# Wider PE passes in the LoRA kernel: one concatenated W/Ws/Wn weight tensor for the bank 5 products, hi and lo of x streamed together in low_rank with a new DVE fold step, and a changed ScalarE order in one batch

A Trainium2 kernel in raw Bass, reviewed for correctness before it was run.

## The reference

~~~python
import numpy as np
import jax
import jax.numpy as jnp
def _softmax(x, axis=-1):
    return jax.nn.softmax(x, axis=axis)
def _gelu(x):
    return jax.nn.gelu(x, approximate=True)
def _silu(x):
    return jax.nn.silu(x)
def _sigmoid(x):
    return jax.nn.sigmoid(x)
def _layernorm(x, axis=-1, eps=1e-05):
    m = jnp.mean(x, axis=axis, keepdims=True)
    v = jnp.var(x, axis=axis, keepdims=True)
    return (x - m) / jnp.sqrt(v + eps)
def _scatter_add(tgt, idx, src, axis=0):
    return tgt.at[idx].add(src)
def _segment_sum(src, seg, n):
    return jax.ops.segment_sum(src, seg, n)
kernel_name = 'mk_cond_resid_d2_seqx_r4_ffe75e'
def setup_inputs(seed: int=0):
    np.random.seed(seed)
    _w = jnp.asarray
    def _rec_inputs():
        import jax
        import jax.numpy as jnp
        _rk = jax.random.key(seed)
        x = -0.000125 + 0.9999 * jax.random.normal(jax.random.fold_in(_rk, 1), (8, 256, 1024), jnp.float32)
        _lenS = 256 - jax.random.randint(jax.random.fold_in(_rk, 7), (8,), 0, max(1, 256 // 4) + 1, jnp.int32)
        _lenS2 = 256 - jax.random.randint(jax.random.fold_in(_rk, 8), (8,), 0, max(1, 256 // 4) + 1, jnp.int32)
        itok_B_0_2 = jax.random.randint(jax.random.fold_in(_rk, 11), (8,), 0, 3, jnp.int32)
        itok_B_0_23 = jax.random.randint(jax.random.fold_in(_rk, 12), (8,), 0, 24, jnp.int32)
        return (x, itok_B_0_2, itok_B_0_23)
    x, itok_B_0_2, itok_B_0_23 = _rec_inputs()
    def _L0_cond_setup():
        import jax, jax.numpy as jnp
        import numpy as np
        B, S, D_IN, D_OUT = (4, 512, 1024, 1024)
        R, NUM_LABELERS = (32, 5)
        LORA_SCALING = 16 / 32
        key = jax.random.key(seed)
        k1, k2, k3, k4, k5 = jax.random.split(key, 5)
        x = jax.random.normal(k1, (B, S, D_IN), dtype=jnp.float32)
        labeler_index = jax.random.randint(k2, (B,), 0, NUM_LABELERS, dtype=jnp.int64)
        W = jax.random.normal(k3, (D_OUT, D_IN), dtype=jnp.float32) * 0.02
        lora_A = jax.random.normal(k4, (NUM_LABELERS, D_IN, R), dtype=jnp.float32) * 0.02
        lora_B_w = jax.random.normal(k5, (D_OUT, R), dtype=jnp.float32) * 0.02
        return {'x': x, 'labeler_index': labeler_index, 'W': W, 'lora_A': lora_A, 'lora_B_w': lora_B_w}
    _L0_cond_all = _L0_cond_setup()
    _L0_cond_in = {k: v for k, v in _L0_cond_all.items() if k in ('W', 'lora_A', 'lora_B_w')}
    del _L0_cond_all
    def _L1_cond_setup():
        import jax, jax.numpy as jnp
        import numpy as np
        R = 16
        ALPHA = 32
        SCALING = ALPHA / R
        SLOTS = 32
        IN_F = 1024
        OUT_F = 1024
        B, T = (8, 256)
        key = jax.random.key(seed)
        k1, k2, k3, k4, k5, k6 = jax.random.split(key, 6)
        x = jax.random.normal(k1, (B, T, IN_F), dtype=jnp.float32)
        adapter_mapping = jax.random.randint(k2, (B,), 0, SLOTS, dtype=jnp.int32)
        W = jax.random.normal(k3, (OUT_F, IN_F), dtype=jnp.float32) * 0.02
        b = jax.random.normal(k4, (OUT_F,), dtype=jnp.float32) * 0.02
        lora_As = jax.random.normal(k5, (SLOTS, IN_F, R), dtype=jnp.float32) * 0.02
        lora_Bs = jax.random.normal(k6, (SLOTS, R, OUT_F), dtype=jnp.float32) * 0.02
        return {'x': x, 'adapter_mapping': adapter_mapping, 'W': W, 'b': b, 'lora_As': lora_As, 'lora_Bs': lora_Bs}
    _L1_cond_all = _L1_cond_setup()
    _L1_cond_in = {k: v for k, v in _L1_cond_all.items() if k in ('W', 'b', 'lora_As', 'lora_Bs')}
    del _L1_cond_all
    return {'x': x, 'itok_B_0_2': itok_B_0_2, 'itok_B_0_23': itok_B_0_23, 'L0_cond_W': _L0_cond_in['W'], 'L0_cond_lora_A': _L0_cond_in['lora_A'], 'L0_cond_lora_B_w': _L0_cond_in['lora_B_w'], 'L1_cond_W': _L1_cond_in['W'], 'L1_cond_b': _L1_cond_in['b'], 'L1_cond_lora_As': _L1_cond_in['lora_As'], 'L1_cond_lora_Bs': _L1_cond_in['lora_Bs']}
def reference(x, itok_B_0_2, itok_B_0_23, L0_cond_W, L0_cond_lora_A, L0_cond_lora_B_w, L1_cond_W, L1_cond_b, L1_cond_lora_As, L1_cond_lora_Bs):
    import jax
    import jax.numpy as jnp
    def _L0_cond_ref(x, labeler_index, W, lora_A, lora_B_w):
        import jax, jax.numpy as jnp
        import numpy as np
        B, S, D_IN, D_OUT = (4, 512, 1024, 1024)
        R, NUM_LABELERS = (32, 5)
        LORA_SCALING = 16 / 32
        base = jnp.einsum('bsi,oi->bso', x, W)
        labelers_A = lora_A[labeler_index]
        low = jnp.einsum('bsi,bir->bsr', x, labelers_A)
        delta = jnp.einsum('bsr,or->bso', low, lora_B_w) * LORA_SCALING
        return base + delta
    def _L1_cond_ref(x, adapter_mapping, W, b, lora_As, lora_Bs):
        import jax, jax.numpy as jnp
        import numpy as np
        R = 16
        ALPHA = 32
        SCALING = ALPHA / R
        SLOTS = 32
        IN_F = 1024
        OUT_F = 1024
        B, T = (8, 256)
        base_out = jnp.einsum('bti,oi->bto', x, W) + b
        A = lora_As[adapter_mapping]
        Bm = lora_Bs[adapter_mapping]
        lora_h = jnp.einsum('bti,bir->btr', x, A)
        lora_out = jnp.einsum('btr,bro->bto', lora_h, Bm)
        return base_out + lora_out * SCALING
    x = x + _L0_cond_ref(x, itok_B_0_2, L0_cond_W, L0_cond_lora_A, L0_cond_lora_B_w)
    x = x + _L1_cond_ref(x, itok_B_0_23, L1_cond_W, L1_cond_b, L1_cond_lora_As, L1_cond_lora_Bs)
    return x
_drawn_inputs = setup_inputs
def setup_inputs(seed=0):
    import zlib
    import numpy as np
    out = dict(_drawn_inputs(seed))
    spreads = {}
    factors = {'L1_cond_b': 5.047}
    for name, (base, spread) in spreads.items():
        noise = np.random.default_rng([zlib.crc32(name.encode()), seed]).standard_normal(out[name].shape)
        drawn = base * np.exp(spread * noise) if base else spread * noise
        out[name] = jnp.asarray(drawn.astype(out[name].dtype))
    for name, factor in factors.items():
        out[name] = (out[name] * factor).astype(out[name].dtype)
    return out
~~~

## The kernel before

This version passed the check below.

Parts that the change does not touch are left out, as marked.

~~~python
from contextlib import ExitStack
import concourse.bass as bass
from concourse import mybir
ACT = mybir.ActivationFunctionType
ALU = mybir.AluOpType
BF16 = mybir.dt.bfloat16
F32 = mybir.dt.float32
F32R = mybir.dt.float32r
B, T, D, RA, RB, NL, NS = 8, 256, 1024, 32, 16, 5, 32
S0, S1 = 0.5, 2.0
K = D // 128
H = K // 2
U = RA + RB
NWARM = 7
class Order:
    def __init__(self, names):
        self.names = list(names)
        self.at = {n: i + 1 for i, n in enumerate(self.names)}
        assert len(self.at) == len(self.names)
PIECES = [(0, 256), (256, 512)]
def loads():
    out = []
# ... lines 23 to 30 left out
def lora_kernel(nc, xT, w0, w1T, la, lb, las, lbs, bias, i0, i1, out):
# ... lines 32 to 51 left out
    act_prog += h([("B21", 0, 1)]) + [("HP", 1)]
    dve_prog += [("HP", 0)] + l_([("B21", 0, 1)]) + [("LP", 0), ("LP", 1)]
    for k in range(1, H):
        act_prog += h([("B21", k, k + 1), ("A12", k, k + 1)])
        if k == H - 1:
            dve_prog += [("I", "B11", 0), ("I", "A11", 0)]
        dve_prog += l_([("B21", k, k + 1), ("A12", k, k + 1)])
    for k in range(H):
        act_prog += h([("B11", k, k + 1), ("A11", k, k + 1)])
        if k + 1 < H:
            dve_prog += [("I", "B11", k + 1), ("I", "A11", k + 1)]
        dve_prog += l_([("B11", k, k + 1), ("A11", k, k + 1)])
    act_prog += [("WH",), ("MZ", 0), ("MZ", 1), ("MZ", 2), ("MZ", 3), ("A1H",), ("WN",)]
    dve_prog += [("WL",)]
    for k in range(H):
# ... lines 67 to 69 left out
        if k == 0:
            dve_prog += [("A1L",)]
        dve_prog += [("S4", k), ("T4", k)] + l_([("S2", k, k + 1), ("T2", k, k + 1)])
        if k == 1:
            dve_prog += [("M11", i) for i in range(H)]
            act_prog += [("GTS", 0), ("T0",), ("BC",), ("BT", 0)]
    for k in range(H):
        act_prog += h([("T1", k, k + 1), ("S1", k, k + 1)])
        dve_prog += l_([("T1", k, k + 1), ("S1", k, k + 1)])
    dve_prog += [("T3", k) for k in range(H)] + [("A1D",), ("WS",)]
    for k in range(H):
        act_prog += h([("S3", k, k + 1)]) + ([("T1",)] if k == 0 else []) + h([("T3", k, k + 1)])
        dve_prog += l_([("S3", k, k + 1), ("T3", k, k + 1)])
        if k in (0, 1):
            act_prog += [("U2s", 2 * k), ("U2s", 2 * k + 1)]
    act_prog += h(two("A22")) + [("A1DH",), ("WSH",), ("P5s", 0), ("P5s", 1)] + h([("B22", 0, 2)])
    act_prog += [("P5s", 2), ("P5s", 3)] + h([("B22", 2, 4)])
    dve_prog += l_(two("A22")) + [("A1DL",), ("WSL",)] + l_(two("B22"))
    dve_prog += [("BR", 0), ("TT",), ("TU",), ("TM",)]
    act_prog += h(two("M11")) + [("TMH",), ("B1H",)] + h(two("S4") + two("T4")) + [("BQ", 0, q) for q in (1, 2, 3)]
    dve_prog += l_(two("M11")) + [("TML",), ("B1L",)] + [("M22", i) for i in range(H)] + l_(two("S4") + two("T4"))
    act_prog += h([("M22", 0, 2)]) + [("BT", 1)] + h([("M22", 2, 4)]) + [("GTS", 1)] + [("BQ", 1, q) for q in (1, 2, 3)]
    dve_prog += l_([("M22", 0, 2)]) + [("BR", 1)] + l_([("M22", 2, 4)]) + [("RG", g, c) for c in range(2) for g in range(2)]
    act_prog += [("xH", 0, 0)] + [("GR", j) for j in range(2)] + [("BH",), ("xH", 0, 1), ("aH", 0), ("gH", 0), ("RH", 0)]
    act_prog += [("RC", 0, g) for g in range(4)]
    dve_prog += [("xL", 0, 0), ("M12", 0), ("xL", 0, 1), ("SA", 0, 1), ("aL", 0), ("SA", 0, 3), ("gL", 0), ("BL",)]
    for i in range(H):
        dve_prog += ([("M12", i)] if i > 0 else []) + ([("SA", 0, 2)] if i == 0 else [("SA", 0, 4)] if i == 1 else l_([("V1", i - 2, i - 1)]))
        dve_prog += [("V1", i), ("V3", i)] + ([("RL", 0)] if i == 1 else [])
        act_prog += h([("V1", i, i + 1)])
        act_prog += h([("M21", 0, 1)] if i == 1 else [("M21", 1, 2), ("M21", 2, 3)] if i == 2 else [])
    act_prog += [("SH", 0, 1)] + h([("V3", 0, 2)]) + [("SH", 0, 2)] + h(two("V2")) + h([("V3", 2, 4)])
    dve_prog += l_([("V1", 2, 3)]) + [("SL", 0, 1)] + l_([("V1", 3, 4), ("V3", 0, 2)]) + [("SL", 0, 2)] + l_(two("V2"))
    act_prog += [("SH", 0, 3), ("SH", 0, 4), ("E1", 0)] + h([("M21", 3, 4)]) + [("UH", 0), ("E2", 0)]
    dve_prog += l_([("V3", 2, 4)]) + [("SL", 0, 3), ("SL", 0, 4)] + l_(one("M21")) + [("V4", i) for i in range(H)]
    dve_prog += [("UT", 0), ("U2", 0), ("UL", 0)] + l_([("V4", 0, 2)])
    act_prog += h(two("V4")) + [("xH", 1, 0), ("E3", 0), ("aH", 1), ("gH", 1), ("xH", 1, 1)]
    dve_prog += [("C22a", 0)] + [("UC", 0, g) for g in range(4)] + l_([("V4", 2, 4)]) + [("xL", 1, 0), ("xL", 1, 1)]
    dve_prog += [("aL", 1), ("gL", 1), ("C11", 0), ("C22b", 0), ("C12", 0)]
    act_prog += [("SH", 1, n) for n in range(1, 5)] + [("E4", 0), ("UH", 1), ("E1", 1), ("RH", 1)]
    dve_prog += [("SL", 1, n) for n in range(1, 5)] + [("UT", 1), ("U2", 1), ("UL", 1), ("RL", 1)]
    dve_prog += [("UC", 1, g) for g in range(4)]
    for b in range(1, B):
        more = b + 1 < B
        act_prog += [("E1", b)] if b > 1 else []
        act_prog += [("RC", b, g) for g in range(4)]
        if more:
            act_prog += [("aH", b + 1), ("gH", b + 1), ("xH", b + 1, 0), ("E2", b), ("xH", b + 1, 1)]
            dve_prog += [("aL", b + 1), ("gL", b + 1), ("xL", b + 1, 0), ("xL", b + 1, 1)]
        else:
            act_prog.append(("E2", b))
        act_prog.append(("E3", b))
        dve_prog.append(("C22a", b))
        if more:
            act_prog += [("UH", b + 1)] + [("SH", b + 1, n) for n in range(1, 5)]
            dve_prog += [("UT", b + 1), ("U2", b + 1), ("UL", b + 1)]
        dve_prog += [("C11", b), ("C22b", b)]
        if more:
            dve_prog += [("SL", b + 1, n) for n in range(1, 4)]
        act_prog.append(("E4", b))
        dve_prog.append(("C12", b))
        if more:
            act_prog.append(("RH", b + 1))
            dve_prog += [("SL", b + 1, 4), ("RL", b + 1)] + [("UC", b + 1, g) for g in range(4)]
    act_at, dve_at = Order(act_prog).at, Order(dve_prog).at
    H_at = {(n[1], k): v for n, v in act_at.items() if n[0] == "H" for k in range(n[2], n[3])}
    L_at = {(n[1], k): v for n, v in dve_at.items() if n[0] == "L" for k in range(n[2], n[3])}
    H_at["A12", 0], L_at["A12", 0] = act_at["HP", 1], dve_at["LP", 1]
    XBANK, ZBANK, YBANK, DBANK, UBANK = (5, 1), 6, 7, 0, 4
    ctx = ExitStack()
    with ctx:
        sem = lambda n: ctx.enter_context(nc.semaphore(n))
        base = -(-nc.sbuf_base // 64) * 64
        arena = ctx.enter_context(nc.sbuf_tensor("arena", [128, (nc.sbuf_usable_end - base) // 4 - 16], F32))
        def at(name, shape, dt, offset):
            return nc.alloc_sbuf_tensor_at(name, [128] + shape, dt, offset=base + offset)
        oR = {q: 8192 * n for n, q in enumerate(("A11", "B12", "A21", "A22", "B11", "B22", "A12", "B21"))}
        raw = {q: at("r" + q, [H, 512], F32, o) for q, o in oR.items()}
        oS = {s: 65536 + 16384 * n for n, s in enumerate("abcdef")}
        slots = {s: at("s" + s, [2, H, 512], F32R, o) for s, o in oS.items()}
        low = {s: at("low" + s, [H, 512], F32, oS[s] + 8192) for s in "ef"}
        oQ = 65536 + 6 * 16384
        assert base + oQ + 48952 <= nc.sbuf_usable_end - 64
        MM11 = at("MM11", [2, H, 512], F32R, oR["A11"])
        MM21 = at("MM21", [2, H, 512], F32R, oR["A12"])
        SH = at("SH", [4, 2, H, 128], F32R, oS["e"])
        zo = [at(f"zo{n}", [512], F32, oR["A21"] + 2048 * i) for i, n in enumerate(("11", "12", "22", "21"))]
        Rg = at("Rg", [2, D], F32, oR["B11"])
        G = at("G", [K, B * RB], F32, oR["B22"])
        R = at("R", [D], F32R, oR["B22"] + 4096)
        ones = at("ones", [T], F32, oR["B22"] + 4096)
        M11 = at("M11", [H, 512], F32, oQ)
        warm = at("warm", [512], BF16, oQ)
        scrap = at("scrap", [16], F32, oQ + 1024)
        A1 = at("A1", [2, K, B * RB], F32R, oQ + 8192)
        A1d = at("A1d", [2, H, B * RB], F32R, oQ + 16384)
        B1 = at("B1", [2, D], F32R, oQ + 20480)
        gts = at("gts", [D], F32, oQ + 28672)
        rawB1 = at("rawB1", [D], F32, oR["B11"])
        W = at("W", [K, 96], F32R, oQ + 32768)
        Ws = at("Ws", [H, 96], F32R, oQ + 35840)
        Wn = at("Wn", [H, 96], F32R, oQ + 37376)
        rawA1 = at("rawA1", [B, K, RB], F32, oQ + 38912)
        Brep = at("Brep", [D], F32, oQ + 38912)
        Tm = at("Tm", [B, RA], F32, oQ + 43008)
        THL = at("THL", [2, B, RA], F32R, oQ + 44032)
        rawB0 = at("rawB0", [K, RA], F32, oQ + 44032)
        Bh = at("Bh", [512], F32, oQ + 20480)
        t0 = at("t0", [256], F32, oQ + 43008)
        t1 = at("t1", [2, 128], F32, oQ + 30720)
        Tt = at("Tt", [RA], F32, oQ + 48704)
        Bt = at("Bt", [512], F32, oQ + 46080)
        ident = at("ident", [128], F32, oQ + 48128)
        mask = at("mask", [B], F32, oQ + 48640)
        mk = at("mk", [1], F32, oQ + 48832)
        braw = at("braw", [D], F32, oR["B21"])
        bhl = at("bhl", [2, D], F32R, oR["A12"])
        xraw = at("xraw", [K, T], F32, oQ + 8192)
        X1 = at("X1", [2, H, T], F32R, oQ + 16384)
        X2 = [at("X20", [2, H, T], F32R, oQ + 24576), at("X21", [2, H, T], F32R, oQ)]
        slot = at("slot", [K, 128], F32R, oQ + 32768)
        STA = [at(f"STA{i}", [T], F32R, oQ + 36864 + 1536 * i) for i in range(2)]
        STC = [at(f"STC{i}", [128], F32R, oQ + 37888 + 1536 * i) for i in range(2)]
        RC = at("RC", [512], F32R, oQ + 39936)
        Rraw = at("Rraw", [D], F32, oQ + 42496)
        rawA0 = at("rawA0", [K, RA], F32, oQ + 46592)
        tmp = at("tmp", [T], F32, oQ + 47616)
        HOME = {"A12": "b", "B21": "d", "A11": "a", "B11": "c", "S2": "e", "T2": "f", "S3": "a", "T3": "f", "S1": "c",
                "A22": "d", "B22": "e", "T1": "b", "S4": "a", "T4": "b", "M22": "c", "V1": "f", "V2": "b", "V3": "a",
                "V4": "d"}
        FROM = {"S3": "A11", "T3": "B12", "S1": "A21", "T1": "B11", "S4": "A12", "T4": "B21", "M22": "A22", "V3": "A21",
                "V4": "A22"}
        def home(q):
            return {"M11": MM11, "M21": MM21}[q] if q in ("M11", "M21") else slots[HOME[q]]
        def source(q, lo, hi):
            if q in ("S2", "V1"):
                return low["e" if q == "S2" else "f"][:, lo:hi, :]
            if q == "T2":
                return low["f"][:, lo:hi, :]
            if q in ("M11", "V2"):
                return M11[:, lo:hi, :]
            if q == "M21":
                return bank[lo][:, :].unsqueeze(1)
            return raw[FROM.get(q, q)][:, lo:hi, :]
        bank = [ctx.enter_context(nc.psum_tensor(f"bank{i}", [128, 512], F32)) for i in range(8)]
        s_pe, s_act, s_dve = sem("s_pe"), sem("s_act"), sem("s_dve")
# ... lines 216 to 231 left out
        def _(eng):
# ... lines 233 to 243 left out
            eng.memset(Ws[:, :, 0:RA].bitcast(F32), 0.0)
            eng.memset(W[:, :, 0:RA].bitcast(F32), 0.0).then_inc(s_pool, 1)
            eng.memset(mk[:, :], -1.0).then_inc(s_pool, 1)
            eng.wait_ge(s_pool, pool_at["mka"])
# ... lines 248 to 255 left out
            for b in range(B):
                eng.dma_start(rawA1[:, b, :, :], las[bass.ds(ia1[b], 1), :, :, :].rearrange(
                    "o p k r -> p (o k) r")).then_inc(d_A1, 16)
            def add(name, k, o, i):
                eng.dma_start(o, i, accum_op=ALU.add).then_inc(d_sum[name, k], 16)
            for k in range(H):
                if k > 1:
# ... lines 263 to 272 left out
            def load_v(b):
                if b >= 1:
                    eng.wait_ge(s_dve, dve_at["RL", b - 1])
                    eng.wait_ge(s_act, act_at["RC", b - 1, 3])
                for o in (96, 112):
# ... lines 278 to 284 left out
            for op in pool_prog[10:]:
# ... lines 286 to 317 left out
                ins.then_inc(s_pool, 1)
        def xhl(b, half, p, k, c):
            return (X1 if half == 0 else X2[b % 2])[:, p, k, c]
        def s_raw(n):
# ... lines 322 to 324 left out
        def _(eng):
# ... lines 326 to 345 left out
            def load_x(b):
                if b >= 1:
                    eng.wait_ge(s_dve, dve_at["SL", b - 1, 4])
                else:
                    eng.wait_ge(s_pe, pe_at["GTa",])
                eng.dma_start(xraw[:, :, :], xT[b]).then_inc(d_x, 16)
            def load_r(b):
                g, q = divmod(b, 4)
                if b >= 1:
                    eng.wait_ge(s_dve, dve_at["RL", b - 1])
                else:
                    eng.wait_ge(s_dve, dve_at["RG", 1, 1])
# ... lines 358 to 398 left out
        def _(eng):
# ... lines 400 to 419 left out
            def wait_home(q, lo, hi):
# ... lines 421 to 423 left out
                if q in last:
                    eng.wait_ge(s_pe, pe_at[last[q]])
                elif q == "M11":
                    eng.wait_ge(s_dve, max(L_at["S3", k] for k in range(lo, hi)))
# ... lines 428 to 430 left out
            for op in act_prog:
# ... lines 432 to 529 left out
                elif k == "xH":
# ... lines 531 to 536 left out
                    elif b == 1:
                        eng.wait_ge(s_dve, dve_at["V4", H - 1])
                    else:
                        eng.wait_ge(s_pe, pe_at["P4", b - 2])
                    ins = copy(xhl(b, h, 0, slice(0, H), slice(0, T)), xraw[:, H * h:H * (h + 1), :])
                elif k == "aH":
                    b = op[1]
                    eng.wait_ge(d_a0, 16 * (b + 1))
                    if b == 0:
                        eng.wait_ge(s_pool, pool_at["slot"])
                    else:
                        eng.wait_ge(s_pe, pe_at["U", b - 1])
# ... lines 549 to 581 left out
        def _(eng):
            def rest(o, i, h):
                return eng.tensor_tensor(o, i, h.bitcast(F32), ALU.subtract)
            for op in dve_prog:
# ... lines 586 to 705 left out
                elif k == "TM":
                    eng.wait_ge(s_dve, dve_at["TU",])
                    eng.wait_ge(s_pool, pool_at["mask"])
                    ins = eng.tensor_tensor(Tm[:, :, :], Tt[:, :].unsqueeze(1).to_broadcast([128, B, RA]),
                                            mask[:, :].unsqueeze(2).to_broadcast([128, B, RA]), ALU.mult)
                elif k == "TML":
                    eng.wait_ge(s_act, act_at["TMH",])
                    ins = rest(THL[:, 1, :, :], Tm[:, :, :], THL[:, 0, :, :])
                elif k == "BR":
                    c = op[1]
                    eng.wait_ge(s_act, act_at["BT", c])
                    if c == 0:
                        eng.wait_ge(s_dve, dve_at["A1DL",])
                        eng.tensor_tensor(Brep[0:32, 0:512], Bh[0:32, :], Bt[0:32, :], ALU.add).then_inc(s_dve, 1)
                        continue
                    ins = eng.scalar_tensor_tensor(out=Brep[0:32, 512 * c:512 * (c + 1)], in0=bank[5][0:32, :],
                                                   scalar=S0, in1=Bt[0:32, :], op0=ALU.mult, op1=ALU.add)
                elif k == "RG":
                    _, g, c = op
                    eng.wait_ge(s_pe, pe_at["TB", g, c])
                    eng.wait_ge(s_act, act_at["BQ", c, 3])
                    ins = eng.tensor_tensor(Rg[:, g, 512 * c:512 * (c + 1)], bank[4 + 2 * g + c][:, :],
                                            Brep[:, 512 * c:512 * (c + 1)], ALU.add)
                elif k == "RL":
                    eng.wait_ge(s_act, act_at["RH", op[1]])
                    eng.wait_ge(s_pool, pool_at["mkc"])
                    ins = eng.scalar_tensor_tensor(out=R[64:128, :], in0=R[64:128, :].bitcast(F32), scalar=mk[64:128, 0:1],
                                                   in1=Rraw[64:128, :], op0=ALU.mult, op1=ALU.add)
                elif k == "BL":
                    eng.wait_ge(s_act, act_at["BH",])
                    ins = rest(bhl[0:1, 1, :], braw[0:1, :], bhl[0:1, 0, :])
                elif k == "xL":
                    _, b, h = op
                    eng.wait_ge(s_act, act_at["xH", b, h])
                    a = slice(0, H), slice(0, T)
                    ins = rest(xhl(b, h, 1, *a), xraw[:, H * h:H * (h + 1), :], xhl(b, h, 0, *a))
                elif k == "SA":
                    n = op[2]
                    xa1, xa2, xb1, xb2 = x_quarters()
                    eng.wait_ge(s_dve, dve_at[{1: ("xL", 0, 1), 3: ("SA", 0, 1), 2: ("SA", 0, 3), 4: ("SA", 0, 2)}[n]])
                    o, i0_, i1_, f = {1: (xb2, xb1, xb2, ALU.add), 3: (xb1, xa1, xb1, ALU.subtract),
                                      2: (xa1, xb2, xa1, ALU.subtract), 4: (xa2, xa2, xa1, ALU.subtract)}[n]
                    ins = eng.tensor_tensor(o, i0_, i1_, f)
                elif k == "SL":
                    _, b, n = op
                    eng.wait_ge(s_act, act_at["SH", b, n])
                    ins = rest(SH[:, n - 1, 1, :, :], s_raw(n), SH[:, n - 1, 0, :, :])
                elif k == "aL":
                    eng.wait_ge(s_act, act_at["aH", op[1]])
                    ins = rest(slot[:, :, RA:2 * RA], rawA0[:, :, :], slot[:, :, 0:RA])
                elif k == "gL":
                    b = op[1]
                    eng.wait_ge(s_act, act_at["gH", b])
                    ins = rest(slot[:, :, 64:64 + RB], G[:, :, RB * b:RB * (b + 1)], slot[:, :, 96:96 + RB])
                elif k == "UT":
                    eng.wait_ge(s_act, act_at["UH", op[1]])
                    ins = rest(tmp[:, :], bank[UBANK][:, 0:T], STA[op[1] % 2][:, :])
                elif k == "U2":
                    b = op[1]
                    eng.wait_ge(s_dve, dve_at["UT", b])
                    ins = eng.tensor_copy(STA[b % 2][64:96, :], bank[UBANK][0:RA, 0:T])
                elif k == "UL":
                    b = op[1]
                    eng.wait_ge(s_dve, dve_at["UT", b])
                    ins = eng.tensor_tensor(STA[b % 2][32:64, :], bank[UBANK][32:64, 0:T], tmp[0:RA, :], ALU.add)
                elif k == "UC":
                    _, b, g = op
                    eng.wait_ge(s_dve, dve_at["UT", b])
                    if b < 2:
                        eng.wait_ge(d_one, 128)
                    t = slice(128 * (g // 2), 128 * (g // 2 + 1))
                    ins = eng.tensor_tensor(STC[b % 2][32 * g:32 * g + RB, :], bank[UBANK][64:64 + RB, t],
                                            tmp[96:96 + RB, t], ALU.add)
                elif k in ("C11", "C22a", "C22b", "C12"):
                    b = op[1]
                    z, bk, n = {"C11": (0, ZBANK, "R"), "C22a": (2, YBANK, "P5"), "C22b": (2, DBANK, "R"),
                                "C12": (1, YBANK, "P3" if b else "R")}[k]
                    eng.wait_ge(s_pe, pe_at[n, b])
                    if k == "C22b":
                        eng.wait_ge(s_dve, dve_at["C22a", b])
                    else:
                        eng.wait_ge(s_act, act_at[("E1", "E2", "E3")[z], b])
                    ins = eng.tensor_tensor(zo[z][:, :], bank[bk][:, :], zo[z][:, :], ALU.add)
                ins.then_inc(s_dve, 1)
        @block.tensor
        def _(eng):
            mm = eng.matmul
            signals = []
            def done(ins, *name):
                signals.append(name)
                ins.then_inc(s_pe, 1)
            eng.wait_ge(s_dve, dve_at["WM",])
            for _ in range(NWARM):
                mm(bank[3][:, :], warm[:, 0:128], warm[:, :], start=True, stop=True)
            cols = lambda i: slice(128 * i, 128 * (i + 1))
            PASSES = ((0, 0), (0, 1), (1, 0))
            def by_rows(name, first, a, b, banks, start):
                sa, sb = home(a), home(b)
                for k in range(H):
                    pieces = (a, k) == ("A12", 0)
                    eng.wait_ge(s_act, H_at[b, k])
                    if not pieces:
                        eng.wait_ge(s_act, H_at[a, k])
                    for i in range(H):
                        bk = bank[banks + i]
                        if k == 0 and first is not None:
                            eng.wait_ge(*first[i])
                        if pieces and i == 0:
                            eng.wait_ge(s_dve, dve_at["HP", 0])
                        elif pieces and i == 2:
                            eng.wait_ge(s_act, act_at["HP", 1])
                        mm(bk[:, :], sa[:, 0, k, cols(i)], sb[:, 0, k, :], start=(start and k == 0), stop=False,
                           skip_group_check=True)
                        if i == 0:
                            eng.wait_ge(s_dve, L_at[b, k])
                        mm(bk[:, :], sa[:, 0, k, cols(i)], sb[:, 1, k, :], start=False, stop=False, skip_group_check=True)
                        if pieces and i % 2 == 0:
                            eng.wait_ge(s_dve, dve_at["LP", i // 2])
                        elif i == 0:
                            eng.wait_ge(s_dve, L_at[a, k])
                        ins = mm(bk[:, :], sa[:, 1, k, cols(i)], sb[:, 0, k, :], start=False, stop=(k == H - 1),
                                 skip_group_check=True)
                        if k == H - 1:
                            done(ins, name, i)
            def by_columns(name, first, a, b, banks, start):
                sa, sb = home(a), home(b)
                for i in range(H):
                    first(i)
                    for n, (x, y) in enumerate(PASSES):
                        for k in range(H):
                            if i == 0 and n == 0:
                                eng.wait_ge(s_act, max(H_at[a, k], H_at[b, k]))
                            elif i == 0 and n == 1:
                                eng.wait_ge(s_dve, L_at[b, k])
                            elif i == 0:
                                eng.wait_ge(s_dve, L_at[a, k])
                            ins = mm(bank[banks + i][:, :], sa[:, x, k, cols(i)], sb[:, y, k, :],
                                     start=(start and n == 0 and k == 0), stop=(n == 2 and k == H - 1),
                                     skip_group_check=True)
                    done(ins, name, i)
            by_rows("m2", None, "A12", "B21", H, True)
            by_rows("m1", None, "A11", "B11", 0, True)
            eng.wait_ge(s_act, act_at["A1H",])
            eng.wait_ge(s_dve, dve_at["A1L",])
            eng.wait_ge(s_act, act_at["MZ", 0])
            for n, (x, y) in enumerate(PASSES):
                for m in range(K):
                    q = slots["a"] if m < H else slots["b"]
                    ins = mm(bank[4][:, :], A1[:, x, m, :], q[:, y, m % H, :],
                             start=(n == 0 and m == 0), stop=(n == 2 and m == K - 1))
            done(ins, "GT", 0)
            eng.wait_ge(s_act, act_at["MZ", 2])
            eng.wait_ge(s_dve, dve_at["WL",])
            for m in range(K):
                ins = mm(bank[6][0:2 * RA, 0:256], W[:, m, RA:3 * RA], A1[:, :, m, :], start=(m == 0), stop=(m == K - 1))
            done(ins, "T")
            eng.wait_ge(s_act, act_at["MZ", 1])
            for m in range(K):
                q = slots["c"] if m < H else slots["d"]
                mm(bank[5][0:64, :], W[:, m, RA:3 * RA], q[:, 0, m % H, :], start=(m == 0), stop=False)
                ins = mm(bank[5][0:64, :], W[:, m, 0:2 * RA], q[:, 1, m % H, :], start=False, stop=(m == K - 1))
            done(ins, "BP", 0)
            by_rows("m6", [(s_dve, dve_at["M11", i]) for i in range(H)], "S2", "T2", 0, False)
            eng.wait_ge(s_act, act_at["T0",])
            for y in range(2):
                ins = eng.transpose(bank[6][:, 128 * y:128 * (y + 1)], t0[:, 128 * y:128 * (y + 1)], ident[:, :])
            done(ins, "TT")
            by_rows("m5", [(s_act, act_at[n]) for n in (("GTS", 0), ("BT", 0), ("T1",), ("MZ", 3))], "S1", "T1", H, True)
            by_rows("m7", [(s_act, act_at["U2s", i]) for i in range(H)], "S3", "T3", 0, False)
            def second_gt(halves):
                for m0 in halves:
                    for n, (x, y) in enumerate(PASSES):
                        for m in range(m0, m0 + H):
                            w, q = (A1[:, x, m, :], slots["c"]) if m < H else (A1d[:, x, m - H, :], slots["d"])
                            ins = mm(bank[7][:, :], w, q[:, y, m % H, :], start=(n == 0 and m == 0),
                                     stop=(n == 2 and m == K - 1), skip_group_check=True)
                return ins
            eng.wait_ge(s_act, act_at["P5s", 3])
            eng.wait_ge(s_dve, L_at["S1", H - 1])
            done(second_gt([0]), "GTa")
            eng.wait_ge(s_dve, max(dve_at["WSL",], L_at["B22", H - 1]))
            eng.wait_ge(s_act, act_at["P5s", 1])
            eng.wait_ge(s_act, act_at["WN",])
            for m in range(K):
                w, q = (Ws, slots["e"]) if m < H else (Wn, slots["f"])
                mm(bank[5][0:64, :], w[:, m % H, RA:3 * RA], q[:, 0, m % H, :], start=(m == 0), stop=False)
                ins = mm(bank[5][0:64, :], w[:, m % H, 0:2 * RA], q[:, 1, m % H, :], start=False, stop=(m == K - 1))
            done(ins, "BP", 1)
            eng.wait_ge(s_act, act_at["A1DH",])
            eng.wait_ge(s_dve, max(dve_at["A1DL",], L_at["A22", H - 1]))
            done(second_gt([H]), "GT", 1)
            eng.wait_ge(s_dve, max(dve_at["TML",], dve_at["B1L",]))
            for c in range(2):
                if c == 0:
                    eng.wait_ge(s_act, max(act_at["P5s", 0], act_at["P5s", 2]))
                else:
                    eng.wait_ge(s_dve, dve_at["BR", 1])
                    eng.wait_ge(s_act, act_at["GTS", 1])
                for n, (x, y) in enumerate(((0, 1), (1, 0), (0, 0))):
                    for g in range(2):
                        r = slice(64 * g, 64 * (g + 1))
                        ins = mm(bank[4 + 2 * g + c][:, :], THL[r, x, 4 * g:4 * g + 4, :].rearrange("p b r -> p (b r)"),
                                 B1[r, y, 512 * c:512 * (c + 1)], start=(n == 0), stop=(n == 2))
                        if n == 2:
                            done(ins, "TB", g, c)
# ... lines 911 to 916 left out
                        ins = eng.transpose(bank[6 + j][:, 128 * n:128 * (n + 1)], gts[:, 128 * i:128 * (i + 1)], ident[:, :])
                    done(ins, "TR", j)
            def third(i):
                if i == 1:
                    transposes()
                eng.wait_ge(s_dve, dve_at["RG", *divmod(i, 2)])
                if i >= 2:
                    eng.wait_ge(s_act, act_at["GR", i - 2])
            by_columns("m3", third, "S4", "B22", H, True)
            by_columns("m4", lambda i: eng.wait_ge(s_dve, dve_at["M22", i]), "A22", "T4", 0, False)
            TA, TB_ = slice(0, 128), slice(128, 256)
            def low_rank(b):
                eng.wait_ge(s_dve, dve_at["xL", b, 1])
                eng.wait_ge(s_dve, dve_at["gL", b])
                if b == 0:
                    eng.wait_ge(s_dve, dve_at["M12", UBANK - H])
                else:
                    eng.wait_ge(s_dve, dve_at["UC", b - 1, 3])
                for p in range(2):
                    for k in range(K):
                        ins = mm(bank[UBANK][:, 0:T], slot[:, k, :], xhl(b, k // H, p, k % H, slice(0, T)),
                                 start=(p == 0 and k == 0), stop=(p == 1 and k == K - 1))
                done(ins, "U", b)
            def product(bk, x, m, start, lead=None, stop=True, passes=range(3)):
                for n in passes:
                    px, pm = ((1, 0), (0, 1), (0, 0))[n]
                    for k in range(H):
                        if lead is not None:
                            lead(n, k)
                        ins = mm(bk[:, :], x(px, k), m(pm, k), start=(start and n == 0 and k == 0),
                                 stop=(stop and n == 2 and k == H - 1), skip_group_check=True)
                return ins
            def delta(bk, b, tok, j, start=False):
                c = slice(512 * j, 512 * (j + 1))
                return mm(bk[:, :], STA[b % 2][:, tok], R[:, c], start=start, stop=True, skip_group_check=True)
            low_rank(0)
            for b in range(B):
                bX, bZ, bY, bD = bank[XBANK[b % 2]], bank[ZBANK], bank[YBANK], bank[DBANK]
                xa1, xb1 = (lambda p, k, t=t: xhl(b, 0, p, k, t) for t in (TA, TB_))
                xa2, xb2 = (lambda p, k, t=t: xhl(b, 1, p, k, t) for t in (TA, TB_))
                s = {n: (lambda p, k, n=n: SH[:, n - 1, p, k, :]) for n in range(1, 5)}
                m_ = lambda q: (lambda p, k: home(q)[:, p, k, :])
                def made(q):
                    if b > 0:
                        return None
                    def lead(p, k):
                        if p == 0:
                            eng.wait_ge(s_act, H_at[q, k])
                        elif p == 1:
                            eng.wait_ge(s_dve, L_at[q, k])
                    return lead
                for step in batch_steps(b):
                    if step == "P1":
# ... lines 970 to 973 left out
                        else:
                            eng.wait_ge(s_dve, dve_at["V4", XBANK[1]])
                        ins = product(bX, xa1, m_("M11"), True, made("M11"))
                    elif step == "P2a":
                        eng.wait_ge(s_dve, dve_at[("C11", b - 1) if b >= 1 else ("M12", ZBANK - H)])
                        product(bZ, xa2, m_("M21"), True, made("M21"), stop=False, passes=(0,))
                        continue
                    elif step == "P2":
                        if b >= 1:
                            eng.wait_ge(s_dve, dve_at["C11", b - 1])
                        product(bZ, xa2, m_("M21"), True, made("M21"), stop=False, passes=range("P2a" in batch_steps(b), 3))
                        eng.wait_ge(s_dve, dve_at["UL", b])
                        eng.wait_ge(s_dve, dve_at["RL", b])
                        ins = delta(bZ, b, TA, 0)
                    elif step == "P6":
                        eng.wait_ge(s_act, act_at["E1", b])
                        eng.wait_ge(s_dve, dve_at["SL", b, 2])
                        ins = product(bX, s[2], m_("V2"), False, made("V2"))
                    elif step == "P5":
                        if b >= 1:
                            eng.wait_ge(s_dve, dve_at["C12", b - 1])
                        else:
                            eng.wait_ge(s_dve, dve_at["M12", YBANK - H])
                        eng.wait_ge(s_dve, dve_at["SL", b, 1])
                        ins = product(bY, s[1], m_("V1"), True, made("V1"))
                    elif step == "P7":
                        eng.wait_ge(s_act, act_at["E2", b])
                        eng.wait_ge(s_dve, dve_at["SL", b, 3])
                        ins = product(bX, s[3], m_("V3"), False, made("V3"))
                    elif step == "D":
                        if b >= 1:
                            eng.wait_ge(s_dve, dve_at["C22b", b - 1])
                        else:
                            eng.wait_ge(s_dve, dve_at["V4", DBANK])
                        ins = delta(bD, b, TB_, 1, start=True)
                    elif step == "U":
# ... lines 1010 to 1019 left out
                    elif step == "P3":
                        eng.wait_ge(s_dve, dve_at["C22a", b])
                        eng.wait_ge(s_dve, dve_at["SL", b, 4])
                        product(bY, s[4], m_("M22"), False, made("M22"), stop=False)
                        ins = delta(bY, b, TA, 1)
# ... lines 1025 to 1030 left out
_INS = ["xT", "w0", "w1T", "la", "lb", "las", "lbs", "bias", "i0", "i1"]
def kernel(**inputs):
# ... lines 1033 to 1050 left out
    args = [nc.dram_tensor(n, arrays[n].shape, mybir.dt.from_np(arrays[n].dtype), kind="ExternalInput").ap()
            for n in _INS]
    out = nc.dram_tensor("out", (B * T, D), F32, kind="ExternalOutput").ap()
# ... lines 1054 to 1057 left out
~~~

## The change

The change cuts and regularises TensorE instructions. `low_rank` now streams both halves of the split x in one 512-column matmul per k. The hi product lands in columns 0:T of the U bank and the lo product in T:2T, and a new DVE step `UX` folds the second half into the residual `tmp`. The weights `W`, `Ws` and `Wn` become views of one flat tensor, so that `up_pass` can take 96-column windows that run on into the next row's zero block. For batch 1, ScalarE does `E2` before `xH` of the next batch.

~~~diff
--- before.py
+++ after.py
@@ -101,29 +101,31 @@
     act_prog += [("SH", 0, 1)] + h([("V3", 0, 2)]) + [("SH", 0, 2)] + h(two("V2")) + h([("V3", 2, 4)])
     dve_prog += l_([("V1", 2, 3)]) + [("SL", 0, 1)] + l_([("V1", 3, 4), ("V3", 0, 2)]) + [("SL", 0, 2)] + l_(two("V2"))
     act_prog += [("SH", 0, 3), ("SH", 0, 4), ("E1", 0)] + h([("M21", 3, 4)]) + [("UH", 0), ("E2", 0)]
     dve_prog += l_([("V3", 2, 4)]) + [("SL", 0, 3), ("SL", 0, 4)] + l_(one("M21")) + [("V4", i) for i in range(H)]
-    dve_prog += [("UT", 0), ("U2", 0), ("UL", 0)] + l_([("V4", 0, 2)])
+    dve_prog += [("UT", 0), ("UX", 0), ("U2", 0), ("UL", 0)] + l_([("V4", 0, 2)])
     act_prog += h(two("V4")) + [("xH", 1, 0), ("E3", 0), ("aH", 1), ("gH", 1), ("xH", 1, 1)]
     dve_prog += [("C22a", 0)] + [("UC", 0, g) for g in range(4)] + l_([("V4", 2, 4)]) + [("xL", 1, 0), ("xL", 1, 1)]
     dve_prog += [("aL", 1), ("gL", 1), ("C11", 0), ("C22b", 0), ("C12", 0)]
     act_prog += [("SH", 1, n) for n in range(1, 5)] + [("E4", 0), ("UH", 1), ("E1", 1), ("RH", 1)]
-    dve_prog += [("SL", 1, n) for n in range(1, 5)] + [("UT", 1), ("U2", 1), ("UL", 1), ("RL", 1)]
+    dve_prog += [("SL", 1, n) for n in range(1, 5)] + [("UT", 1), ("UX", 1), ("U2", 1), ("UL", 1), ("RL", 1)]
     dve_prog += [("UC", 1, g) for g in range(4)]
     for b in range(1, B):
         more = b + 1 < B
         act_prog += [("E1", b)] if b > 1 else []
         act_prog += [("RC", b, g) for g in range(4)]
         if more:
-            act_prog += [("aH", b + 1), ("gH", b + 1), ("xH", b + 1, 0), ("E2", b), ("xH", b + 1, 1)]
+            act_prog += [("aH", b + 1), ("gH", b + 1)]
+            act_prog += [("E2", b), ("xH", b + 1, 0)] if b == 1 else [("xH", b + 1, 0), ("E2", b)]
+            act_prog.append(("xH", b + 1, 1))
             dve_prog += [("aL", b + 1), ("gL", b + 1), ("xL", b + 1, 0), ("xL", b + 1, 1)]
         else:
             act_prog.append(("E2", b))
         act_prog.append(("E3", b))
         dve_prog.append(("C22a", b))
         if more:
             act_prog += [("UH", b + 1)] + [("SH", b + 1, n) for n in range(1, 5)]
-            dve_prog += [("UT", b + 1), ("U2", b + 1), ("UL", b + 1)]
+            dve_prog += [("UT", b + 1), ("UX", b + 1), ("U2", b + 1), ("UL", b + 1)]
         dve_prog += [("C11", b), ("C22b", b)]
         if more:
             dve_prog += [("SL", b + 1, n) for n in range(1, 4)]
         act_prog.append(("E4", b))
@@ -165,11 +167,10 @@
         A1d = at("A1d", [2, H, B * RB], F32R, oQ + 16384)
         B1 = at("B1", [2, D], F32R, oQ + 20480)
         gts = at("gts", [D], F32, oQ + 28672)
         rawB1 = at("rawB1", [D], F32, oR["B11"])
-        W = at("W", [K, 96], F32R, oQ + 32768)
-        Ws = at("Ws", [H, 96], F32R, oQ + 35840)
-        Wn = at("Wn", [H, 96], F32R, oQ + 37376)
+        Wall = at("Wall", [2 * K, 96], F32R, oQ + 32768)
+        W, Ws, Wn = Wall[:, 0:K, :], Wall[:, K:K + H, :], Wall[:, K + H:2 * K, :]
         rawA1 = at("rawA1", [B, K, RB], F32, oQ + 38912)
         Brep = at("Brep", [D], F32, oQ + 38912)
         Tm = at("Tm", [B, RA], F32, oQ + 43008)
         THL = at("THL", [2, B, RA], F32R, oQ + 44032)
@@ -759,19 +760,22 @@
                     ins = rest(slot[:, :, 64:64 + RB], G[:, :, RB * b:RB * (b + 1)], slot[:, :, 96:96 + RB])
                 elif k == "UT":
                     eng.wait_ge(s_act, act_at["UH", op[1]])
                     ins = rest(tmp[:, :], bank[UBANK][:, 0:T], STA[op[1] % 2][:, :])
+                elif k == "UX":
+                    eng.wait_ge(s_dve, dve_at["UT", op[1]])
+                    ins = eng.tensor_tensor(tmp[:, :], bank[UBANK][:, T:2 * T], tmp[:, :], ALU.add)
                 elif k == "U2":
                     b = op[1]
                     eng.wait_ge(s_dve, dve_at["UT", b])
                     ins = eng.tensor_copy(STA[b % 2][64:96, :], bank[UBANK][0:RA, 0:T])
                 elif k == "UL":
                     b = op[1]
-                    eng.wait_ge(s_dve, dve_at["UT", b])
+                    eng.wait_ge(s_dve, dve_at["UX", b])
                     ins = eng.tensor_tensor(STA[b % 2][32:64, :], bank[UBANK][32:64, 0:T], tmp[0:RA, :], ALU.add)
                 elif k == "UC":
                     _, b, g = op
-                    eng.wait_ge(s_dve, dve_at["UT", b])
+                    eng.wait_ge(s_dve, dve_at["UX", b])
                     if b < 2:
                         eng.wait_ge(d_one, 128)
                     t = slice(128 * (g // 2), 128 * (g // 2 + 1))
                     ins = eng.tensor_tensor(STC[b % 2][32 * g:32 * g + RB, :], bank[UBANK][64:64 + RB, t],
@@ -796,8 +800,16 @@
                 ins.then_inc(s_pe, 1)
             eng.wait_ge(s_dve, dve_at["WM",])
             for _ in range(NWARM):
                 mm(bank[3][:, :], warm[:, 0:128], warm[:, :], start=True, stop=True)
+            wflat = Wall[:, :, :].rearrange("p k r -> p (k r)")
+            def up_pass(m, half, q, last):
+                for y in range(2):
+                    lo = 96 * (8 * half + m) + RA * (1 - y)
+                    n = 2 * RA if last else 3 * RA
+                    ins = mm(bank[5][0:n, :], wflat[:, lo:lo + n], q[:, y, m % H, :], start=(m == 0 and y == 0),
+                             stop=(m == K - 1 and y == 1), skip_group_check=True)
+                return ins
             cols = lambda i: slice(128 * i, 128 * (i + 1))
             PASSES = ((0, 0), (0, 1), (1, 0))
             def by_rows(name, first, a, b, banks, start):
                 sa, sb = home(a), home(b)
@@ -860,11 +872,9 @@
                 ins = mm(bank[6][0:2 * RA, 0:256], W[:, m, RA:3 * RA], A1[:, :, m, :], start=(m == 0), stop=(m == K - 1))
             done(ins, "T")
             eng.wait_ge(s_act, act_at["MZ", 1])
             for m in range(K):
-                q = slots["c"] if m < H else slots["d"]
-                mm(bank[5][0:64, :], W[:, m, RA:3 * RA], q[:, 0, m % H, :], start=(m == 0), stop=False)
-                ins = mm(bank[5][0:64, :], W[:, m, 0:2 * RA], q[:, 1, m % H, :], start=False, stop=(m == K - 1))
+                ins = up_pass(m, 0, slots["c"] if m < H else slots["d"], False)
             done(ins, "BP", 0)
             by_rows("m6", [(s_dve, dve_at["M11", i]) for i in range(H)], "S2", "T2", 0, False)
             eng.wait_ge(s_act, act_at["T0",])
             for y in range(2):
@@ -886,11 +896,9 @@
             eng.wait_ge(s_dve, max(dve_at["WSL",], L_at["B22", H - 1]))
             eng.wait_ge(s_act, act_at["P5s", 1])
             eng.wait_ge(s_act, act_at["WN",])
             for m in range(K):
-                w, q = (Ws, slots["e"]) if m < H else (Wn, slots["f"])
-                mm(bank[5][0:64, :], w[:, m % H, RA:3 * RA], q[:, 0, m % H, :], start=(m == 0), stop=False)
-                ins = mm(bank[5][0:64, :], w[:, m % H, 0:2 * RA], q[:, 1, m % H, :], start=False, stop=(m == K - 1))
+                ins = up_pass(m, 1, slots["e"] if m < H else slots["f"], m == K - 1)
             done(ins, "BP", 1)
             eng.wait_ge(s_act, act_at["A1DH",])
             eng.wait_ge(s_dve, max(dve_at["A1DL",], L_at["A22", H - 1]))
             done(second_gt([H]), "GT", 1)
@@ -931,12 +939,11 @@
                 if b == 0:
                     eng.wait_ge(s_dve, dve_at["M12", UBANK - H])
                 else:
                     eng.wait_ge(s_dve, dve_at["UC", b - 1, 3])
-                for p in range(2):
-                    for k in range(K):
-                        ins = mm(bank[UBANK][:, 0:T], slot[:, k, :], xhl(b, k // H, p, k % H, slice(0, T)),
-                                 start=(p == 0 and k == 0), stop=(p == 1 and k == K - 1))
+                for k in range(K):
+                    x = (X1 if k < H else X2[b % 2])[:, :, k % H, :]
+                    ins = mm(bank[UBANK][:, :], slot[:, k, :], x, start=(k == 0), stop=(k == K - 1))
                 done(ins, "U", b)
             def product(bk, x, m, start, lead=None, stop=True, passes=range(3)):
                 for n in passes:
                     px, pm = ((1, 0), (0, 1), (0, 0))[n]
~~~

## The check

The check is the build for the chip, then a run in the instruction-level simulator with its race detector on. The run must end, and the outputs must be finite and agree with the reference within bounds. The ways it can end:

A. it passes
B. a data race: two accesses to the same memory (SBUF, PSUM or DRAM) that nothing orders, a PSUM bank conflict among them
C. a semaphore race: a wait that different increments can meet, or an increment or clear that is not ordered with a wait and can change what the wait sees
D. deadlock or hang: instructions wait on each other for ever, whether the build finds the cycle, the simulator stops, or the run times out
E. NaN or inf turns up in an output or on the way
F. wrong values: finite, but they differ from the reference by more than the check allows
G. a read of memory that was never written or still holds another tile's data, or an access out of bounds
H. the build refuses the kernel: no space, an operand or instruction that the hardware rules do not allow, or a check of the builder such as low-precision accumulation
I. the chip stops the program with an error

## The review, before the run

**Consumers of the U bank.** `low_rank` now leaves slot·x_hi in columns 0:256 and slot·x_lo in 256:512.
- `UT` forms the residual of the first half.
- `UX` adds `bank[UBANK][:, T:2T]` into `tmp` on all 128 rows.
- `UL` becomes A0lo·x_hi + (residual + A0hi·x_lo), and `UC` does the same for G on rows 64:80 and 96:112.
- `U2` wants only the hi part and still reads 0:T.
- Only lo·lo is dropped, a second-order term. Values hold.

**Ordering around `tmp`.** `UX` waits for `UT`, and `UL` and `UC` now wait for `UX`. The next `UT` comes after `UH`, then PE `U`, and `low_rank` waits for `("UC", b - 1, 3)`. Every reader of the old `tmp` is therefore finished. `UX` has one PSUM input and one SBUF input, and its output matches its SBUF input exactly.

**Bank 4, now written over 512 columns.** For b=0 the gate is `("M12", UBANK - H)`. `P2a` and `P5` gate whole-bank writes of banks 6 and 7 on the matching `M12`, so `M12` is the last reader there and by symmetry here. For b≥1, `UC 3` follows `UX`, `U2` and `UL` in DVE order. No other shown step uses bank 4 in the batch loop.

**Operand shape.** `X1[:, :, k % H, :]` is [128, 2, 256] against a 512-wide output. The existing T product already feeds `A1[:, :, m, :]` to a flat 256-wide output. 512 fp32 fill one bank exactly.

**Semaphore counts.** `UX` is added for b=0, b=1 and b=2..7, once each. It falls through to `ins.then_inc(s_dve, 1)`, and every threshold comes from `Order`.

**Wall layout.** 16·96·4 = 6144 bytes, from 32768 to 38912. This equals the old W (3072) + Ws (1536) + Wn (1536) at the same offsets.

**Windows of `up_pass`.**
- With y=0, lo = 96m+32 gives [hi, lo, next row's zeros]. With y=1 it gives [zeros, hi, lo]. Rows 0:64 of bank 5 are as before, and rows 64:96 gain a term that no shown reader uses.
- At half 1, m=7, y=0, 96 columns would end at 1568, past 1536. The `last` flag cuts this to 64.
- At half 0, m=7, y=0, the window ends at 800 and so reads `Ws[0, 0:32]` at BP 0, earlier than before. That memset precedes the W memset on Pool. Its increment comes after both, so the ordering that BP 0 already needed for W's zeros covers it. Later Ws hi/lo writes should touch other columns.
- At half 1, m=3, the window reads Wn row 0, after `act_at["WN",]`.

**Bank 5 rows 64:96.** `MZ 1` and `P5s 1` cleared the whole bank before each pass. m5 waits for `BT 0`, and TB waits for `BR 1`.

**ScalarE order in batch 1.** `xH 2 0` now follows `E2 1`, which should wait for `P6 1`. For a cycle, `P6 1` would have to need `xH 2 0`. `low_rank(2)` needs `xL 2 1`, whose `xH 2 1` already came after `E2 1`, so U must already follow `P6` in batch 1. DVE work after `xL 2 1` already depended on `E2 1`; only `xL 2 0` is newly delayed. No cycle appears.

**Least trusted place.** In half 1 the group starts on 96 rows but stops on 64. Rows 64:96 of bank 5 are never closed, and TB later starts there without `skip_group_check`. The flag on `up_pass` should keep that group out of the bookkeeping, but the checker's code is not shown. The written-bits are unaffected, because TB's start clears all four quadrants. Next are the hidden bodies of `WS` and `UH`, and the unseen `batch_steps`.

Chances: A 80%, B 4%, C 1%, D 4%, E 1%, F 3%, G 2%, H 4%, I 1%.

Forecast: A.

## The result

The version passed the check. It also gave the right result on a Trainium2 chip.

## An earlier try

An earlier version of this change read memory that it had not written, or went out of bounds:

~~~text
RuntimeError: Attempt to read data for sbuf tensor Wall_87 (id: 45) accessed memory that's potentially conflicting with
  - W_84 (line 147, 
~~~

From that version to this one:

~~~diff
--- before.py
+++ after.py
@@ -162,22 +162,20 @@
         ones = at("ones", [T], F32, oR["B22"] + 4096)
         M11 = at("M11", [H, 512], F32, oQ)
         warm = at("warm", [512], BF16, oQ)
         scrap = at("scrap", [16], F32, oQ + 1024)
         A1 = at("A1", [2, K, B * RB], F32R, oQ + 8192)
         A1d = at("A1d", [2, H, B * RB], F32R, oQ + 16384)
         B1 = at("B1", [2, D], F32R, oQ + 20480)
         gts = at("gts", [D], F32, oQ + 28672)
         rawB1 = at("rawB1", [D], F32, oR["B11"])
-        W = at("W", [K, 96], F32R, oQ + 32768)
-        Ws = at("Ws", [H, 96], F32R, oQ + 35840)
-        Wn = at("Wn", [H, 96], F32R, oQ + 37376)
         Wall = at("Wall", [2 * K, 96], F32R, oQ + 32768)
+        W, Ws, Wn = Wall[:, 0:K, :], Wall[:, K:K + H, :], Wall[:, K + H:2 * K, :]
         rawA1 = at("rawA1", [B, K, RB], F32, oQ + 38912)
         Brep = at("Brep", [D], F32, oQ + 38912)
         Tm = at("Tm", [B, RA], F32, oQ + 43008)
         THL = at("THL", [2, B, RA], F32R, oQ + 44032)
         rawB0 = at("rawB0", [K, RA], F32, oQ + 44032)
         Bh = at("Bh", [512], F32, oQ + 20480)
         t0 = at("t0", [256], F32, oQ + 43008)
         t1 = at("t1", [2, 128], F32, oQ + 30720)
         Tt = at("Tt", [RA], F32, oQ + 48704)
~~~

## Which parts matter

Each of these was run through the same check:

- the change without its part at lines 769 to 773 (from `eng.wait_ge(s_dve, dve_at["UT", b])`) of the kernel before: failed with a data race ("RaceCondition: Single-core race (core 0) / READ(tmp_112) without proper synchronization with prior op WRITE(tmp_112) which is DVE instruction #165, but this READ is only synchronized with DVE instructions through #164. / Prior Instruction I-1769 : DVE TensorTensor wait:S[s_dve]>=163 out=[dt.float32@tmp_112_set:[[256, 128], [1, 256]]] in=[dt.float32@bank4_set+256:[[512, 128], [1, 256]], dt.float32@tmp_112_set:[[256, 128], [1, 256]]] op=AluOpType.add  update:S[s_dve]++1")
- the change without its part at lines 890 to 938 (from `w, q = (Ws, slots["e"]) if m < H else (Wn, slots["f"])`) of the kernel before: passed the check

## Why

**Order of the accumulations into `tmp`.** `UX` rewrites `tmp` in place, and `UL` and `UC` read it. All of these run on the Vector engine, and `("UX", b)` stands before `("UL", b)` and the four `UC` steps in `dve_prog`. That position is not enough.

With lines 769 to 773 left as they were, `UL` and `UC` wait only for `dve_at["UT", b]`, and the check failed. The message is "READ(tmp_112) without proper synchronization with prior op WRITE(tmp_112) which is DVE instruction #165, but this READ is only synchronized with DVE instructions through #164". The prior instruction printed is an add that reads `bank4_set+256`, which is `UX`. The two edits to `dve_at["UX", b]` close this. `UX` itself waits for `UT`, and `U2` may keep its wait on `UT` because it reads only the bank and not `tmp`.

**Reuse of `tmp` and bank 4.** `low_rank` waits for `("UC", b - 1, 3)` before it overwrites the bank. `UX`, `U2` and `UL` each add one to `s_dve` before that count, so the count covers them. `dve_prog` gains one `UX` per batch, and the `s_dve` thresholds shown come from `Order`, so none of them had to be changed by hand.

**One tensor for the weights.** The earlier try kept `W`, `Ws` and `Wn` as tensors of their own on the same bytes as `Wall`. It was refused: "Attempt to read data for sbuf tensor Wall_87 (id: 45) accessed memory that's potentially conflicting with". The bytes were written as `W` and read as `Wall`. The line `W, Ws, Wn = Wall[:, 0:K, :], Wall[:, K:K + H, :], Wall[:, K + H:2 * K, :]` makes writers and readers name one tensor. Offsets and sizes are the same in both versions, so the naming alone decided it.

**Windows of `up_pass`.** A window of 96 from 96m+32 takes hi, lo and the next row's first 32 columns. In half 0, m=7 covers 704 to 800 and so reads row 0 of `Ws`, whose zeros are set just before those of `W`. In half 1, m=7 starts at 1472. With `n = 2 * RA` it ends at 1536, the end of `Wall`; with 96 it would end at 1568. That slip was not run. The third block lands on rows 64:96 of bank 5, and the other terms on rows 0:64 are as before.

**Sums in bank 4.** One matmul per k now fills 512 fp32 columns, exactly one bank, with a single `start=(k == 0)`. The hi products stand in 0:T and the lo products in T:2T, and `UX` adds the second half to the residual.

**What the evidence does not settle.** The change without lines 890 to 938 also passed. That part holds the half-1 `up_pass` call and the new `low_rank` loop. So the half-1 call is not needed to pass.

More telling, that run kept `UX` while `low_rank` wrote only 0:T. By the lines shown, `UX` then added what m3 had left in columns T:2T of bank 4. If so, the check's bounds do not notice a wrong addend of that size there, and its pass says little about the exactness of the `UX` term. The correctness of that term rests on reading the code. The changed place of `E2` in batch 1 was not run on its own, so nothing shows whether it matters.

## On a chip

This version also gave the right result on a Trainium2 chip, by the result shown. The race that the detector reported without the `UX` waits is related to one measured on silicon: the Trainium skill's page "VectorE: DVE Perf Modes" reports stale reads when one Vector instruction reads what the previous one wrote with no semaphore between them. In those measurements one intervening Vector instruction also removed the stale reads, and here `U2` stands between `UX` and `UL`, so the page does not show that this race would give wrong values on the chip. Nothing shown tells whether the chip's comparison was tighter than the simulator's, or whether the change is faster.

## The review in hindsight

The forecast was right. One step that decided it was "`UL` and `UC` now wait for `UX`": the run without those two edits ended in a data race on `tmp`. The review did not say that order on the one engine would have been too little. Its "`UC 3` follows `UX`, `U2` and `UL` in DVE order" is right for the gate of `low_rank`: the threshold for `UC 3` is a position in that order, so the `s_dve` count includes their increments.

The Wall paragraph has a real gap. It closed the layout with "at the same offsets", which was equally true of the earlier try that was refused. What the check needed besides is that `W`, `Ws` and `Wn` are views of `Wall`, and the review does not mention the views.

"Values hold" was argued well from the code. The run that passed with the old `low_rank` suggests that the check would not have caught an error of that size there. The place called least trusted, the group that starts on 96 rows and stops on 64, passed as it stands.

## What to carry to other kernels

When a step that rewrites a buffer is put between its producer and its readers on one engine, check that each reader of the buffer waits for the new step; program order on the Vector engine did not satisfy the race detector here. When several buffers are merged into one window, make the old names views of the new tensor, because a read through one tensor of bytes written through another was refused here. A pass within error bounds does not prove a small correction term; check such a term by reading who wrote every column it adds.
